# A change to a kernel

A Trainium2 kernel in Tile for eight cores. Each change is traced through the code before it is run; then its result is given, and at the end why.

## The inputs

From the reference program:

~~~python
kernel_name = 'mk_flamingo_gated_d1_seqx_r4_aeed24'
~~~

The reference program's inputs, by name, type and shape, before any split over the cores:

~~~text
x: bfloat16 [16, 256, 256]
ctx_1024: bfloat16 [16, 256, 256]
g_xattn: bfloat16 [1]
g_ffn: bfloat16 [1]
L0_xattn_w_q: bfloat16 [256, 256]
L0_xattn_b_q: bfloat16 [256]
L0_xattn_w_k: bfloat16 [256, 256]
L0_xattn_b_k: bfloat16 [256]
L0_xattn_w_v: bfloat16 [256, 256]
L0_xattn_b_v: bfloat16 [256]
L0_xattn_w_o: bfloat16 [256, 256]
L0_xattn_b_o: bfloat16 [256]
L0_ffn_conf_w: bfloat16 [8, 256]
L0_ffn_conf_b: bfloat16 [8]
L0_ffn_gate_w: bfloat16 [8, 1024, 256]
L0_ffn_up_w: bfloat16 [8, 1024, 256]
L0_ffn_down_w: bfloat16 [8, 256, 1024]
L0_ffn_wealth: bfloat16 [8]
~~~

## The kernel

This version passes the check below.

~~~python
import concourse.bass as bass
import concourse.tile as tile
from concourse import dve_ops, mybir
BF = mybir.dt.bfloat16
F32 = mybir.dt.float32
F16 = mybir.dt.float16
ENGS = [mybir.EngineType.PE, mybir.EngineType.Activation, mybir.EngineType.DVE]
I32 = mybir.dt.int32
U32 = mybir.dt.uint32
ALU = mybir.AluOpType
ACTF = mybir.ActivationFunctionType
AX = mybir.AxisListType
PSUM = bass.MemoryType.PSUM
GROUPS = [list(range(8))]
ALL8 = ("core_a", "core_b", "hbm")
def input_shard_spec():
    return {
        "x": (ALL8, None, None),
        "ctx_1024": (ALL8, None, None),
        "L0_ffn_gate_w": (None, ALL8, None),
        "L0_ffn_up_w": (None, ALL8, None),
        "L0_ffn_down_w": (None, None, ALL8),
    }
def kernel(tc, ins, outs):
    nc = tc.nc
    from contextlib import ExitStack
    with ExitStack() as es:
        sb = es.enter_context(tc.tile_pool(name="sb", bufs=1))
        wk = es.enter_context(tc.tile_pool(name="wk", bufs=2))
        es1 = es.enter_context(ExitStack())
        p1 = es1.enter_context(tc.tile_pool(name="p1", bufs=1))
        def row(ap):
            return ap.rearrange("(o n) -> o n", o=1)
        x_sb = sb.tile([128, 4, 256], BF, name="x_sb")
        ctx_sb = p1.tile([128, 4, 256], BF, name="ctx_sb")
        nc.sync.dma_start(out=x_sb[:], in_=ins["x"][:].rearrange("b (t p) d -> p (b t) d", p=128))
        nc.scalar.dma_start(out=ctx_sb[:], in_=ins["ctx_1024"][:].rearrange("b (t p) d -> p (b t) d", p=128))
        wnat = {}
        for i, n in enumerate(("q", "k", "v", "o")):
            wnat[n] = p1.tile([128, 2, 256], BF, name=f"wnat_{n}")
            eng = nc.sync if i % 2 == 0 else nc.scalar
            eng.dma_start(out=wnat[n][:], in_=ins[f"L0_xattn_w_{n}"][:].rearrange("(o p) d -> p o d", p=128))
        brow = {}
        for n in ("q", "k"):
            brow[n] = sb.tile([1, 16, 32], BF, name=f"brow_{n}")
            nc.vector.memset(brow[n][:], 0.0)
            if n == "k":
                nc.vector.memset(brow[n][:, :, 16:17], 1.0)
            nc.sync.dma_start(out=brow[n][:, :, 0:16], in_=row(ins[f"L0_xattn_b_{n}"][:]).rearrange("o (h d) -> o h d", d=16))
        for n in ("v", "o"):
            brow[n] = sb.tile([1, 256], BF, name=f"brow_{n}")
            nc.sync.dma_start(out=brow[n][:], in_=row(ins[f"L0_xattn_b_{n}"][:]))
        gate_sb = p1.tile([128, 8, 256], BF, name="gate_sb")
        up_sb = p1.tile([128, 8, 256], BF, name="up_sb")
        down_sb = p1.tile([128, 8, 2, 128], BF, name="down_sb")
        nc.sync.dma_start(out=gate_sb[:], in_=ins["L0_ffn_gate_w"][:].rearrange("e p d -> p e d"))
        nc.scalar.dma_start(out=up_sb[:], in_=ins["L0_ffn_up_w"][:].rearrange("e p d -> p e d"))
        nc.sync.dma_start(out=down_sb[:], in_=ins["L0_ffn_down_w"][:].rearrange("e (o p) i -> p e o i", p=128))
        misc = sb.tile([1, 32], BF, name="misc")
        nc.sync.dma_start(out=misc[:, 0:1], in_=row(ins["g_xattn"][:]))
        nc.sync.dma_start(out=misc[:, 1:2], in_=row(ins["g_ffn"][:]))
        nc.sync.dma_start(out=misc[:, 8:16], in_=row(ins["L0_ffn_conf_b"][:]))
        nc.sync.dma_start(out=misc[:, 16:24], in_=row(ins["L0_ffn_wealth"][:]))
        conf_sb = sb.tile([8, 256], BF, name="conf_sb")
        nc.sync.dma_start(out=conf_sb[:], in_=ins["L0_ffn_conf_w"][:])
        identf = sb.tile([128, 128], F32, name="identf")
        ident = sb.tile([128, 128], BF, name="ident")
        nc.gpsimd.memset(identf[:], 0.0)
        nc.gpsimd.affine_select(out=identf[:], in_=identf[:], compare_op=ALU.not_equal, fill=1.0, base=0, pattern=[[-1, 128]], channel_multiplier=1)
        nc.vector.tensor_copy(out=ident[:], in_=identf[:])
        ones = sb.tile([1, 256], BF, name="ones")
        nc.vector.memset(ones[:], 1.0)
        onesf = sb.tile([1, 128], F32, name="onesf")
        nc.vector.memset(onesf[:], 1.0)
        miscf = sb.tile([1, 32], F32, name="miscf")
        nc.vector.tensor_copy(out=miscf[:, 0:2], in_=misc[:, 0:2])
        nc.vector.tensor_copy(out=miscf[:, 8:24], in_=misc[:, 8:24])
        zeros = sb.tile([1, 512], BF, name="zeros")
        nc.gpsimd.memset(zeros[:], 0.0)
        mhalf = sb.tile([128, 1], F32, name="mhalf")
        nc.vector.memset(mhalf[:], -0.5)
        iota8 = sb.tile([128, 4, 2, 8], F32, name="iota8")
        nc.gpsimd.iota(iota8[:], pattern=[[0, 4], [0, 2], [1, 8]], base=0, channel_multiplier=0, allow_small_or_imprecise_dtypes=True)
        slots = sb.tile([128, 1024], F16, name="slots")
        nc.gpsimd.iota(slots[:], pattern=[[1, 1024]], base=1, channel_multiplier=0, allow_small_or_imprecise_dtypes=True)
        onesb = sb.tile([128, 128], BF, name="onesb")
        nc.gpsimd.memset(onesb[:], 1.0)
        tri = sb.tile([128, 128], BF, name="tri")
        nc.gpsimd.affine_select(out=tri[:], in_=onesb[:], compare_op=ALU.is_gt, fill=0.0, base=0, pattern=[[1, 128]], channel_multiplier=-1)
        all_w = [sb.tile([128, 8, 1536], BF, name=f"all_w{k}") for k in range(4)]
        with tc.tile_pool(name="ps1", bufs=1, space=PSUM) as ps:
            def pE():
                return ps.tile([128, 1024], F32, name="pE", tag="E", bufs=2)
            def pM(shape=(128, 512), dt=F32):
                return ps.tile(list(shape), dt, name="pM", tag="M", bufs=2)
            def pA(shape, dt=F32):
                return ps.tile(list(shape), dt, name="pA", tag="A", bufs=1)
            def pT(shape, dt=BF):
                return ps.tile(list(shape), dt, name="pT", tag="T", bufs=1)
            wT = {}
            for n in ("q", "k", "v", "o"):
                pt = pM((128, 2, 256), BF)
                for ib in range(2):
                    for ob in range(2):
                        nc.tensor.transpose(pt[:, ib, ob * 128:(ob + 1) * 128], wnat[n][:, ob, ib * 128:(ib + 1) * 128], ident[:])
                if n in ("q", "k"):
                    wT[n] = sb.tile([128, 2, 16, 32], BF, name=f"wT_{n}")
                    nc.gpsimd.memset(wT[n][:], 0.0)
                    nc.vector.tensor_copy(out=wT[n][:, :, :, 0:16], in_=pt[:].rearrange("p i (h d) -> p i h d", d=16))
                else:
                    wT[n] = sb.tile([128, 2, 256], BF, name=f"wT_{n}")
                    nc.vector.tensor_copy(out=wT[n][:], in_=pt[:])
            gps = pT((128, 2), F32)
            nc.tensor.matmul(gps[:], lhsT=onesf[:], rhs=miscf[:, 0:2], start=True, stop=True)
            tg = sb.tile([128, 2], F32, name="tg")
            nc.scalar.activation(out=tg[:], in_=gps[:], func=ACTF.Tanh)
            def layernorm(src_tile, t, dst):
                st = wk.tile([128, 6], F32, name="ln_st", tag="ln_st")
                mv = wk.tile([128, 2], F32, name="ln_mv", tag="ln_mv")
                rs = wk.tile([128, 1], F32, name="ln_rs", tag="ln_rs")
                nc.vector.bn_stats(out=st[:], in_=src_tile[:, t, :])
                nc.vector.bn_aggr(out=mv[:], in_=st[:])
                nc.vector.tensor_scalar(rs[:], mv[:, 1:2], 1e-5, None, ALU.add)
                nc.gpsimd.tensor_tensor(out=rs[:], in0=rs[:], in1=mhalf[:], op=ALU.pow)
                nc.vector.tensor_scalar(dst, src_tile[:, t, :], mv[:, 0:1], rs[:], ALU.subtract, ALU.mult)
            xn = sb.tile([128, 4, 256], BF, name="xn")
            xnT, ctxT, qp, kp, va = [], [], [], [], []
            for b in range(2):
                pt = pM((128, 2, 256), BF)
                for qt in range(2):
                    layernorm(x_sb, 2 * b + qt, xn[:, 2 * b + qt, :])
                    for ib in range(2):
                        nc.tensor.transpose(pt[:, ib, qt * 128:(qt + 1) * 128], xn[:, 2 * b + qt, ib * 128:(ib + 1) * 128], ident[:])
                xt = p1.tile([128, 2, 256], BF, name=f"xnT{b}")
                nc.scalar.copy(out=xt[:], in_=pt[:])
                pt = pM((128, 2, 256), BF)
                for qt in range(2):
                    for ib in range(2):
                        nc.tensor.transpose(pt[:, ib, qt * 128:(qt + 1) * 128], ctx_sb[:, 2 * b + qt, ib * 128:(ib + 1) * 128], ident[:])
                ct = p1.tile([128, 2, 256], BF, name=f"ctxT{b}")
                nc.vector.tensor_copy(out=ct[:], in_=pt[:])
                def proj(n, src):
                    pe = pE()
                    for g in range(4):
                        o = pe[:, g * 256:(g + 1) * 256]
                        for ib in range(2):
                            nc.tensor.matmul(o, lhsT=wT[n][:, ib, g * 4:(g + 1) * 4, :].rearrange("p h d -> p (h d)"), rhs=src[:, ib, :], start=(ib == 0), stop=False)
                        nc.tensor.matmul(o, lhsT=brow[n][:, g * 4:(g + 1) * 4, :].rearrange("p h d -> p (h d)"), rhs=ones[:], start=False, stop=True)
                    return pe
                pe = proj("q", xt)
                q = p1.tile([128, 4, 256], BF, name=f"qp{b}")
                nc.scalar.activation(out=q[:].rearrange("p g n -> p (g n)"), in_=pe[:], func=ACTF.Copy, scale=0.25)
                pe = proj("k", ct)
                k = p1.tile([128, 4, 256], BF, name=f"kp{b}")
                nc.vector.tensor_copy(out=k[:].rearrange("p g n -> p (g n)"), in_=pe[:])
                v = p1.tile([128, 2, 16, 17], BF, name=f"va{b}")
                nc.gpsimd.memset(v[:, :, :, 16:17], 1.0)
                pv = pM((128, 2, 256))
                for kt in range(2):
                    for ib in range(2):
                        nc.tensor.matmul(pv[:, kt, :], lhsT=ct[:, ib, kt * 128:(kt + 1) * 128], rhs=wT["v"][:, ib, :], start=(ib == 0), stop=False)
                    nc.tensor.matmul(pv[:, kt, :], lhsT=ones[:, 0:128], rhs=brow["v"][:], start=False, stop=True)
                nc.scalar.copy(out=v[:, :, :, 0:16], in_=pv[:].rearrange("p t (h d) -> p t h d", d=16))
                xnT.append(xt); ctxT.append(ct); qp.append(q); kp.append(k); va.append(v)
            my_w = [p1.tile([128, 1536], BF, name=f"my_w{k}") for k in range(4)]
            for e in range(8):
                pt = pM((128, 768), BF)
                for ib in range(2):
                    nc.tensor.transpose(pt[:, ib * 128:(ib + 1) * 128], gate_sb[:, e, ib * 128:(ib + 1) * 128], ident[:])
                    nc.tensor.transpose(pt[:, 256 + ib * 128:256 + (ib + 1) * 128], up_sb[:, e, ib * 128:(ib + 1) * 128], ident[:])
                    nc.tensor.transpose(pt[:, 512 + ib * 128:512 + (ib + 1) * 128], down_sb[:, e, ib, :], ident[:])
                nc.vector.tensor_copy(out=my_w[e // 2][:, (e % 2) * 768:(e % 2 + 1) * 768], in_=pt[:])
            with tc.collective(replica_groups=GROUPS, shared_outs=[w[:] for w in all_w], sems=4) as cc:
                for k in range(4):
                    inc = cc.remote_dma_broadcast_einops(all_w[k][:], my_w[k][:], remote_sem=cc.sems[k], repeat="R p f -> S p R f")
                    cc.wait_inc(cc.sems[k], inc, acquire=[all_w[k][:]])
            x1 = sb.tile([128, 4, 256], F32, name="x1")
            for b in range(2):
                mpad = p1.tile([128, 2, 16, 32], BF, name=f"mpad{b}")
                nc.gpsimd.memset(mpad[:], 0.0)
                att = p1.tile([128, 2, 256], BF, name=f"att{b}")
                for g in range(4):
                    for j in range(4):
                        h = g * 4 + j
                        pm = pM((128, 2, 256))
                        r = slice(32 * j, 32 * j + 32)
                        for qt in range(2):
                            nc.tensor.matmul(pm[:, qt, :], lhsT=qp[b][r, g, qt * 128:(qt + 1) * 128], rhs=kp[b][r, g, :], start=True, stop=True)
                        nc.vector.tensor_reduce(out=mpad[:, :, h, 16:17].rearrange("p t o -> p (t o)"), in_=pm[:], axis=AX.X, op=ALU.max, negate=True)
                    mt = pT((128, 256))
                    for qt in range(2):
                        nc.tensor.transpose(mt[:, qt * 128:(qt + 1) * 128], mpad[:, qt, g * 4:(g + 1) * 4, :].rearrange("p h d -> p (h d)"), ident[:])
                    qa = wk.tile([128, 256], BF, name="qa", tag="qa")
                    nc.vector.tensor_tensor(out=qa[:], in0=mt[:], in1=qp[b][:, g, :], op=ALU.add)
                    pa = pA((128, 2, 4, 17))
                    for jp in range(2):
                        pe = pE()
                        pev = pe[:].rearrange("p (j k q) -> p j k q", j=2, k=2)
                        for jj in range(2):
                            r = slice(32 * (2 * jp + jj), 32 * (2 * jp + jj) + 32)
                            for kb in range(2):
                                nc.tensor.matmul(pev[:, jj, kb, :], lhsT=kp[b][r, g, kb * 128:(kb + 1) * 128], rhs=qa[r, :], start=True, stop=True)
                        pt_ = wk.tile([128, 2, 2, 256], BF, name="pexp", tag="pexp", bufs=3)
                        nc.scalar.activation(out=pt_[:].rearrange("p j k q -> p (j k q)"), in_=pe[:], func=ACTF.Exp)
                        for jj in range(2):
                            j = 2 * jp + jj
                            for qt in range(2):
                                for kb in range(2):
                                    nc.tensor.matmul(pa[:, qt, j, :], lhsT=pt_[:, jj, kb, qt * 128:(qt + 1) * 128], rhs=va[b][:, kb, g * 4 + j, :], start=(kb == 0), stop=(kb == 1))
                    rc = wk.tile([128, 2, 4, 1], F32, name="rc", tag="rc")
                    nc.vector.reciprocal(out=rc[:], in_=pa[:, :, :, 16:17])
                    for qt in range(2):
                        nc.vector.tensor_tensor(
                            out=att[:, qt, g * 64:(g + 1) * 64].rearrange("p (h d) -> p h d", d=16),
                            in0=pa[:, qt, :, 0:16], in1=rc[:, qt].to_broadcast([128, 4, 16]), op=ALU.mult)
                pt = pM((128, 2, 256), BF)
                for qt in range(2):
                    for ib in range(2):
                        nc.tensor.transpose(pt[:, ib, qt * 128:(qt + 1) * 128], att[:, qt, ib * 128:(ib + 1) * 128], ident[:])
                aT = wk.tile([128, 2, 256], BF, name="aT", tag="aT")
                nc.scalar.copy(out=aT[:], in_=pt[:])
                po = pM((128, 2, 256))
                for qt in range(2):
                    for ib in range(2):
                        nc.tensor.matmul(po[:, qt, :], lhsT=aT[:, ib, qt * 128:(qt + 1) * 128], rhs=wT["o"][:, ib, :], start=(ib == 0), stop=False)
                    nc.tensor.matmul(po[:, qt, :], lhsT=ones[:, 0:128], rhs=brow["o"][:], start=False, stop=True)
                nc.vector.scalar_tensor_tensor(out=x1[:, 2 * b:2 * b + 2, :], in0=po[:], scalar=tg[:, 0:1], in1=x_sb[:, 2 * b:2 * b + 2, :], op0=ALU.mult, op1=ALU.add)
            xf = p1.tile([128, 4, 256], F32, name="xf")
            xb = sb.tile([128, 4, 256], BF, name="xb")
            xTf = p1.tile([128, 2, 512], F32, name="xTf")
            for t in range(4):
                layernorm(x1, t, xf[:, t, :])
                nc.scalar.copy(out=xb[:, t, :], in_=xf[:, t, :])
                pt = pM((128, 2, 128))
                for ib in range(2):
                    nc.tensor.transpose(pt[:, ib, :], xf[:, t, ib * 128:(ib + 1) * 128], identf[:])
                nc.vector.tensor_copy(out=xTf[:, :, t * 128:(t + 1) * 128], in_=pt[:])
            conf_f = sb.tile([8, 256], F32, name="conf_f")
            nc.vector.tensor_copy(out=conf_f[:], in_=conf_sb[:])
            pc = pT((128, 2, 8), F32)
            for ib in range(2):
                nc.tensor.transpose(pc[:, ib, :], conf_f[:, ib * 128:(ib + 1) * 128], identf[0:8, 0:8])
            confT = sb.tile([128, 2, 8], F32, name="confT")
            nc.vector.tensor_copy(out=confT[:], in_=pc[:])
            pw = pT((128, 8), F32)
            nc.tensor.matmul(pw[:], lhsT=onesf[:], rhs=miscf[:, 16:24], start=True, stop=True)
            wealth = sb.tile([128, 8], F32, name="wealth")
            nc.vector.tensor_copy(out=wealth[:], in_=pw[:])
            pl = pA((128, 4, 8))
            for t in range(4):
                for ib in range(2):
                    nc.tensor.matmul(pl[:, t, :], lhsT=xTf[:, ib, t * 128:(t + 1) * 128], rhs=confT[:, ib, :], start=(ib == 0), stop=False)
                nc.tensor.matmul(pl[:, t, :], lhsT=onesf[:], rhs=miscf[:, 8:16], start=False, stop=True)
            bids = sb.tile([128, 4, 8], F32, name="bids")
            nc.scalar.activation(out=bids[:], in_=pl[:], func=ACTF.Tanh, scale=0.5)
            nc.vector.tensor_scalar(bids[:], bids[:], 0.5, 0.5, ALU.mult, ALU.add)
            nc.vector.tensor_tensor(out=bids[:], in0=bids[:], in1=wealth[:].rearrange("p (o e) -> p o e", o=1).to_broadcast([128, 4, 8]), op=ALU.mult)
            top = sb.tile([128, 4, 8], F32, name="top")
            idx = sb.tile([128, 4, 8], U32, name="idx")
            for t in range(4):
                nc.vector.max(out=top[:, t, :], in_=bids[:, t, :])
                nc.vector.max_index(out=idx[:, t, :], in_max=top[:, t, :], in_values=bids[:, t, :])
            dw = sb.tile([128, 4, 1], F32, name="dw")
            w12 = sb.tile([128, 4, 2], F32, name="w12")
            nc.vector.tensor_tensor(out=dw[:], in0=top[:, :, 1:2], in1=top[:, :, 0:1], op=ALU.subtract)
            nc.scalar.activation(out=dw[:], in_=dw[:], func=ACTF.Exp)
            idxf = sb.tile([128, 4, 2, 1], F32, name="idxf")
            nc.vector.tensor_copy(out=idxf[:], in_=idx[:, :, 0:2].rearrange("p t (k o) -> p t k o", o=1))
            oh = sb.tile([128, 4, 2, 8], BF, name="oh")
            nc.vector.tensor_tensor(out=oh[:], in0=iota8[:], in1=idxf[:].to_broadcast([128, 4, 2, 8]), op=ALU.is_equal)
            sel = sb.tile([128, 4, 8], BF, name="sel")
            nc.vector.tensor_tensor(out=sel[:], in0=oh[:, :, 0, :], in1=oh[:, :, 1, :], op=ALU.add)
            before = sb.tile([128, 4, 8], BF, name="before")
            pre = sb.tile([128, 4, 16], BF, name="pre")
            to = sb.tile([128, 2, 8], BF, name="to")
            nc.gpsimd.memset(before[:, 0, :], 0.0)
            nc.gpsimd.memset(pre[:], 0.0)
            for t in range(3):
                nc.vector.tensor_tensor(out=before[:, t + 1, :], in0=before[:, t, :], in1=sel[:, t, :], op=ALU.add)
            nc.vector.tensor_tensor(out=to[:, 0, :], in0=before[:, 3, :], in1=sel[:, 3, :], op=ALU.add)
            nc.vector.tensor_tensor(out=pre[:, 0, 8:16], in0=before[:, 3, :], in1=sel[:, 3, :], op=ALU.add)
            nc.vector.tensor_tensor(out=pre[:, 1, 8:16], in0=pre[:, 0, 7:15], in1=pre[:, 0, 6:14], op=ALU.add)
            nc.vector.tensor_tensor(out=pre[:, 2, 8:16], in0=pre[:, 1, 8:16], in1=pre[:, 1, 6:14], op=ALU.add)
            nc.vector.tensor_tensor(out=to[:, 1, :], in0=pre[:, 2, 8:16], in1=pre[:, 2, 4:12], op=ALU.add)
            pns = pT((128, 16), F32)
            nc.tensor.matmul(pns[:], lhsT=onesb[:], rhs=to[:].rearrange("p a e -> p (a e)"), start=True, stop=True)
            prk = pA((128, 4, 8))
            nc.tensor.matmul(prk[:].rearrange("p t e -> p (t e)"), lhsT=tri[:], rhs=sel[:].rearrange("p t e -> p (t e)"), start=True, stop=False)
            nc.tensor.matmul(prk[:].rearrange("p t e -> p (t e)"), lhsT=onesb[:], rhs=before[:].rearrange("p t e -> p (t e)"), start=False, stop=True)
            ns = sb.tile([128, 16], I32, name="ns")
            nc.vector.tensor_scalar(ns[:, 0:8], pns[:, 0:8], 1.0, None, ALU.max)
            nc.vector.tensor_copy(out=ns[:, 8:16], in_=pns[:, 8:16])
            rk = sb.tile([128, 4, 8], F32, name="rk")
            nc.vector.scalar_tensor_tensor(out=rk[:], in0=prk[:], scalar=1.0, in1=sel[:], op0=ALU.add, op1=ALU.mult)
            base = sb.tile([128, 1, 8], F32, name="base")
            nc.vector.tensor_copy(out=base[:, 0, :], in_=pns[:, 8:16])
            place = sb.tile([128, 4, 1, 8], F32, name="place")
            nc.vector.tensor_tensor(out=place[:, :, 0, :], in0=rk[:], in1=base[:].to_broadcast([128, 4, 8]), op=ALU.add)
            prod = sb.tile([128, 4, 2, 8], F32, name="prod")
            pos = sb.tile([128, 4, 2], F32, name="pos")
            nc.vector.tensor_tensor(out=prod[:], in0=oh[:], in1=place[:].to_broadcast([128, 4, 2, 8]), op=ALU.mult)
            nc.vector.tensor_reduce(out=pos[:], in_=prod[:], axis=AX.X, op=ALU.add)
            nc.vector.tensor_scalar(w12[:, :, 0:1], dw[:], 1.0, None, ALU.add)
            nc.vector.reciprocal(out=w12[:, :, 0:1], in_=w12[:, :, 0:1])
            nc.vector.tensor_tensor(out=w12[:, :, 1:2], in0=dw[:], in1=w12[:, :, 0:1], op=ALU.mult)
            nc.vector.tensor_scalar(w12[:], w12[:], tg[:, 1:2], None, ALU.mult)
        es1.close()
        p2 = es.enter_context(tc.tile_pool(name="p2", bufs=1, reuse_waits="tile"))
        w2 = es.enter_context(tc.tile_pool(name="w2", bufs=2, reuse_waits="tile"))
        order = es.enter_context(tc.manual_schedule(engines=set(ENGS)))
        why = "counts of 512 tokens, clamped to 1 or more, and their prefix sums"
        def load(i, lim, engines):
            return list(nc.values_load_multi_w_load_instructions(ns[0:1, 4 * i:4 * i + 4], engines=engines, min_val=lim[0], max_val=lim[1], skip_runtime_bounds_check_because=why)[1])
        num = load(0, (1, 512), ENGS) + load(1, (1, 512), ENGS)
        regs = {}
        for eng in (nc.vector, nc.tensor, nc.scalar):
            regs[eng] = [eng.shape_register(e) for e in range(8)]
            for e in range(0, 8, 4):
                eng.move_shape(regs[eng][e:e + 4], [[(1, num[e + i])] for i in range(4)])
        with tc.tile_pool(name="ps2", bufs=1, space=PSUM, reuse_waits="tile") as ps:
            ya = p2.tile([128, 1536], BF, name="ya")
            yb = p2.tile([128, 1536], BF, name="yb")
            picks, xgs = {}, {}
            yps = ps.tile([128, 2, 512], F32, name="yps", tag="y", bufs=1)
            for ob in range(2):
                nc.tensor.matmul(yps[:, ob, :], lhsT=zeros[:, 0:128], rhs=zeros[:], start=True, stop=True)
            def shaped(ap, eng, e):
                return ap.shape_from_register(regs[eng][e])
            def mark(e):
                picks[e] = w2.tile([128, 4, 512], BF, name="picks", tag="picks")
                for t in range(4):
                    nc.vector.tensor_scalar(shaped(picks[e][:, t, :], nc.vector, e), shaped(slots[:, 0:512], nc.vector, e), rk[:, t, e:e + 1], None, ALU.is_equal)
            def gather(e):
                px = [ps.tile([128, 512], F32, name="px", tag=tg_, bufs=3) for tg_ in "gu"]
                for t in range(4):
                    for ib in range(2):
                        nc.tensor.matmul(shaped(px[ib][:], nc.tensor, e), lhsT=xb[:, t, ib * 128:(ib + 1) * 128], rhs=shaped(picks[e][:, t, :], nc.tensor, e), start=(t == 0), stop=(t == 3))
                xgs[e] = w2.tile([128, 2, 512], BF, name="xg", tag="xg")
                nc.scalar.activation(out=shaped(xgs[e][:, 0, :], nc.scalar, e), in_=shaped(px[0][:], nc.scalar, e), func=ACTF.Copy)
                nc.vector.tensor_copy(out=shaped(xgs[e][:, 1, :], nc.vector, e), in_=shaped(px[1][:], nc.vector, e))
            wsel = p2.tile([128, 4, 1024], BF, name="wsel")
            wselT = p2.tile([128, 8, 512], BF, name="wselT")
            def weigh(t):
                half = w2.tile([128, 2, 1024], BF, name="half", tag="half", bufs=2)
                for k in range(2):
                    nc.gpsimd.tensor_scalar(half[:, k, :], slots[:], pos[:, t, k:k + 1], w12[:, t, k:k + 1], ALU.is_equal, ALU.mult)
                nc.gpsimd.tensor_tensor(out=wsel[:, t, :], in0=half[:, 0, :], in1=half[:, 1, :], op=ALU.add)
            def turn(c):
                pt = ps.tile([128, 512], BF, name="pwT", tag="g", bufs=3)
                for t in range(4):
                    nc.tensor.transpose(pt[:, t * 128:(t + 1) * 128], wsel[:, t, c * 128:(c + 1) * 128], ident[:])
                nc.scalar.copy(out=wselT[:, c, :], in_=pt[:])
            mark(0)
            off = load(2, (0, 1024), ENGS[1:]) + load(3, (0, 1024), ENGS[1:])
            gather(0)
            for t in range(4):
                weigh(t)
            pend = []
            def down(e, r, h):
                k, eo = e // 2, (e % 2) * 768
                for ob in range(2):
                    nc.tensor.matmul(shaped(yps[:, ob, :], nc.tensor, e), lhsT=all_w[k][:, r, eo + 512 + ob * 128:eo + 512 + (ob + 1) * 128], rhs=shaped(h[:], nc.tensor, e), start=(r == 0), stop=(r == 7))
                if r == 7:
                    nc.scalar.copy(out=ya[:, bass.ds(off[e], 512)], in_=yps[:, 0, :])
                    nc.vector.tensor_copy(out=yb[:, bass.ds(off[e], 512)], in_=yps[:, 1, :])
            for e in range(8):
                k, eo = e // 2, (e % 2) * 768
                for r in range(8):
                    pg = ps.tile([128, 512], F32, name="pg", tag="g", bufs=3)
                    pu = ps.tile([128, 512], F32, name="pu", tag="u", bufs=3)
                    for ib in range(2):
                        nc.tensor.matmul(shaped(pg[:], nc.tensor, e), lhsT=all_w[k][:, r, eo + ib * 128:eo + (ib + 1) * 128], rhs=shaped(xgs[e][:, ib, :], nc.tensor, e), start=(ib == 0), stop=(ib == 1))
                    for ib in range(2):
                        nc.tensor.matmul(shaped(pu[:], nc.tensor, e), lhsT=all_w[k][:, r, eo + 256 + ib * 128:eo + 256 + (ib + 1) * 128], rhs=shaped(xgs[e][:, ib, :], nc.tensor, e), start=(ib == 0), stop=(ib == 1))
                    sg = w2.tile([128, 512], BF, name="sg", tag="sg", bufs=4)
                    nc.scalar.activation(out=shaped(sg[:], nc.scalar, e), in_=shaped(pg[:], nc.scalar, e), func=ACTF.Silu)
                    h = w2.tile([128, 512], BF, name="h", tag="h", bufs=6)
                    nc.vector.custom_op(dve_ops.TENSOR_MUL_SAT, out=shaped(h[:], nc.vector, e), in0=shaped(pu[:], nc.vector, e), in1=shaped(sg[:], nc.vector, e), s0=3e38, s1=-3e38)
                    pend.append((e, r, h))
                    keep = {2: 3, 3: 4, 4: 3}.get(r, 2)
                    while len(pend) > keep:
                        down(*pend.pop(0))
                    if r == 2 and e < 7:
                        mark(e + 1)
                    if r == 5 and e < 7:
                        gather(e + 1)
                    if e == 7:
                        turn(r)
            while pend:
                down(*pend.pop(0))
            yn = p2.tile([128, 8, 2, 128], BF, name="yn")
            for c in range(8):
                pt = ps.tile([128, 2, 128], BF, name="pyn", tag="gu"[c % 2], bufs=3)
                for ob, y in enumerate((ya, yb)):
                    nc.tensor.transpose(pt[:, ob, :], y[:, c * 128:(c + 1) * 128], ident[:])
                if c % 2:
                    nc.scalar.copy(out=yn[:, c], in_=pt[:])
                else:
                    nc.vector.tensor_copy(out=yn[:, c], in_=pt[:])
            res = p2.tile([128, 4, 256], BF, name="res")
            for t in range(4):
                po = ps.tile([128, 256], F32, name="po", tag="gu"[t % 2], bufs=3)
                for c in range(8):
                    nc.tensor.matmul(po[:], lhsT=wselT[:, c, t * 128:(t + 1) * 128], rhs=yn[:, c].rearrange("p o d -> p (o d)"), start=(c == 0), stop=(c == 7))
                nc.vector.tensor_tensor(out=res[:, t, :], in0=po[:], in1=x1[:, t, :], op=ALU.add)
            every = p2.tile([128, 8, 1024], BF, name="every")
            with tc.collective(replica_groups=GROUPS, shared_outs=[every[:]], sems=1) as cc:
                inc = cc.remote_dma_broadcast_einops(every[:], res[:].rearrange("p t d -> p (t d)"), remote_sem=cc.sems[0], repeat="R p f -> S p R f")
                cc.wait_inc(cc.sems[0], inc, acquire=[every[:]])
            ov = outs[0][:].rearrange("(r b) (t p) d -> p r (b t) d", r=8, p=128)
            for r in range(8):
                eng = nc.sync if r % 2 == 0 else nc.scalar
                eng.dma_start(out=ov[:, r], in_=every[:, r, :].rearrange("p (t d) -> p t d", d=256))
~~~

## The check

Each version is built for the chip and then run in the instruction-level simulator with its race detector on. The run must end, and the outputs must be finite and agree with the reference within bounds. A version can fail by a data race, a semaphore race, a deadlock, NaN or inf, wrong values, a read of memory that it has not written, or a refusal by the build. The simulator fills memory that was never written with NaN and refuses most reads of bytes that still belong to an earlier tile. Tile gives a tile its slot at its first write; tiles of one tag take their slots in the order in which the code first writes them, while other ready work may be reordered; a deadlock over slots is found when the kernel is built.

## Change 1, to the kernel above

~~~diff
--- before.py
+++ after.py
@@ -282,6 +282,8 @@
             nc.vector.tensor_tensor(out=pre[:, 1, 8:16], in0=pre[:, 0, 7:15], in1=pre[:, 0, 6:14], op=ALU.add)
             nc.vector.tensor_tensor(out=pre[:, 2, 8:16], in0=pre[:, 1, 8:16], in1=pre[:, 1, 6:14], op=ALU.add)
             nc.vector.tensor_tensor(out=to[:, 1, :], in0=pre[:, 2, 8:16], in1=pre[:, 2, 4:12], op=ALU.add)
+            warm = sb.tile([128, 1], F32, name="warm")
+            nc.scalar.activation(out=warm[:], in_=dw[:, 0, :], func=ACTF.Silu)
             pns = pT((128, 16), F32)
             nc.tensor.matmul(pns[:], lhsT=onesb[:], rhs=to[:].rearrange("p a e -> p (a e)"), start=True, stop=True)
             prk = pA((128, 4, 8))
@@ -320,6 +322,10 @@
         with tc.tile_pool(name="ps2", bufs=1, space=PSUM, reuse_waits="tile") as ps:
             ya = p2.tile([128, 1536], BF, name="ya")
             yb = p2.tile([128, 1536], BF, name="yb")
+            yes = []
+            for i in range(2):
+                yes.append(p2.tile([128, 2, 512], BF, name=f"ye{i}"))
+                nc.gpsimd.memset(yes[i][:], 0.0)
             picks, xgs = {}, {}
             yps = ps.tile([128, 2, 512], F32, name="yps", tag="y", bufs=1)
             for ob in range(2):
@@ -340,29 +346,37 @@
                 nc.vector.tensor_copy(out=shaped(xgs[e][:, 1, :], nc.vector, e), in_=shaped(px[1][:], nc.vector, e))
             wsel = p2.tile([128, 4, 1024], BF, name="wsel")
             wselT = p2.tile([128, 8, 512], BF, name="wselT")
-            def weigh(t):
-                half = w2.tile([128, 2, 1024], BF, name="half", tag="half", bufs=2)
-                for k in range(2):
-                    nc.gpsimd.tensor_scalar(half[:, k, :], slots[:], pos[:, t, k:k + 1], w12[:, t, k:k + 1], ALU.is_equal, ALU.mult)
-                nc.gpsimd.tensor_tensor(out=wsel[:, t, :], in0=half[:, 0, :], in1=half[:, 1, :], op=ALU.add)
+            halves = {}
+            def weigh(t, i):
+                if i == 0:
+                    halves[t] = w2.tile([128, 2, 1024], BF, name="half", tag="half", bufs=1)
+                half = halves[t]
+                if i < 2:
+                    nc.vector.tensor_scalar(half[:, i, :], slots[:], pos[:, t, i:i + 1], w12[:, t, i:i + 1], ALU.is_equal, ALU.mult)
+                else:
+                    nc.vector.tensor_tensor(out=wsel[:, t, :], in0=half[:, 0, :], in1=half[:, 1, :], op=ALU.add)
             def turn(c):
                 pt = ps.tile([128, 512], BF, name="pwT", tag="g", bufs=3)
                 for t in range(4):
                     nc.tensor.transpose(pt[:, t * 128:(t + 1) * 128], wsel[:, t, c * 128:(c + 1) * 128], ident[:])
-                nc.scalar.copy(out=wselT[:, c, :], in_=pt[:])
+                if c % 2:
+                    nc.scalar.copy(out=wselT[:, c, :], in_=pt[:])
+                else:
+                    nc.vector.tensor_copy(out=wselT[:, c, :], in_=pt[:])
             mark(0)
-            off = load(2, (0, 1024), ENGS[1:]) + load(3, (0, 1024), ENGS[1:])
+            off = load(2, (0, 1024), [mybir.EngineType.Pool]) + load(3, (0, 1024), [mybir.EngineType.Pool])
             gather(0)
-            for t in range(4):
-                weigh(t)
             pend = []
             def down(e, r, h):
                 k, eo = e // 2, (e % 2) * 768
                 for ob in range(2):
                     nc.tensor.matmul(shaped(yps[:, ob, :], nc.tensor, e), lhsT=all_w[k][:, r, eo + 512 + ob * 128:eo + 512 + (ob + 1) * 128], rhs=shaped(h[:], nc.tensor, e), start=(r == 0), stop=(r == 7))
                 if r == 7:
-                    nc.scalar.copy(out=ya[:, bass.ds(off[e], 512)], in_=yps[:, 0, :])
-                    nc.vector.tensor_copy(out=yb[:, bass.ds(off[e], 512)], in_=yps[:, 1, :])
+                    ye = yes[e % 2]
+                    nc.scalar.activation(out=shaped(ye[:, 0, :], nc.scalar, e), in_=shaped(yps[:, 0, :], nc.scalar, e), func=ACTF.Copy)
+                    nc.vector.tensor_copy(out=shaped(ye[:, 1, :], nc.vector, e), in_=shaped(yps[:, 1, :], nc.vector, e))
+                    nc.gpsimd.tensor_copy(out=ya[:, bass.ds(off[e], 512)], in_=ye[:, 0, :])
+                    nc.gpsimd.tensor_copy(out=yb[:, bass.ds(off[e], 512)], in_=ye[:, 1, :])
             for e in range(8):
                 k, eo = e // 2, (e % 2) * 768
                 for r in range(8):
@@ -384,8 +398,10 @@
                         mark(e + 1)
                     if r == 5 and e < 7:
                         gather(e + 1)
-                    if e == 7:
-                        turn(r)
+                    if e < 4 and r in (3, 5, 7):
+                        weigh(e, (r - 3) // 2)
+                    if e >= 4 and r in (3, 7):
+                        turn(2 * (e - 4) + r // 4)
             while pend:
                 down(*pend.pop(0))
             yn = p2.tile([128, 8, 2, 128], BF, name="yn")
~~~

### Trace

1. The diff, in order.
 - `warm` [128,1] F32 in `sb`, written by a ScalarE Silu of `dw[:, 0, :]`.
 - `yes`: `ye0`, `ye1` [128,2,512] BF in `p2`, zeroed on GpSimd.
 - `weigh(t, i)`: three parts on VectorE instead of GpSimd; tag `half` goes from bufs 2 to 1.
 - `turn(c)`: odd `c` evacuated by ScalarE, even `c` by VectorE; PSUM tag `g`.
 - `off` loaded on Pool only; the upfront `weigh` loop is gone.
 - `down` at r == 7: shaped evacuation of `yps` to `ye`, then GpSimd copies 512 columns into `ya`/`yb` at `off[e]`.
 - Loop: `weigh` at e<4, r 3/5/7; `turn` at e>=4, r 3/7.

2. `warm`. Its input `dw` was written by the subtract and then by the Exp. Shapes are [128,1] on both sides. `dw` lies in (0,1], so Silu is finite. Nobody reads `warm`. Later readers of `dw` only read it. The Trainium skill (ScalarE: Activation LUTs) puts the cost of a switch of sets at time, with loads placed by the compiler, so values are untouched. Closed.

3. Space, in bytes per partition with 32-byte padding.
 - `sb`: x_sb 2048, brow 3072, the constants from misc to tri 6368, all_w 98304, wT 6144, xn 2048, x1 4096, xb 2048, conf_f 1024, which makes 125152. Small tiles (tg, confT, wealth, bids, top, idx, dw, w12, idxf, oh, sel, before, pre, to, ns, rk, base, place, prod, pos) are 1664, giving 126816; `warm` 32 gives 126848.
 - `wk`: 192 + 1024 + 6144 + 2048 + 64 = 9472.
 - `p2`: ya+yb 6144, ye 4096, wsel 8192, wselT 8192, yn 4096, res 2048, every 16384 = 49152.
 - `w2`: picks 8192, xg 4096, half 4096, sg 4096, h 6144 = 26624.
 - Sum 212096 against about 212,800, so about 700 bytes remain. The `ye` bytes equal the removed `half` buffer, and the net growth is 32. In phase one `p1` is 59520, total 195840. It fits.

4. Is `ye` read unwritten? The GpSimd copy reads all 512 columns, but `out=shaped(ye[:, 0, :], ...)` writes only n. `nc.gpsimd.memset(yes[i][:], 0.0)` fills the whole tile beforehand. At e=0 with n=130, columns 130..511 are 0; at e=2 the columns past its own count may hold e=0's results, finite. The shaped read of `yps` covers the n columns that the matmuls of this expert wrote. Closed by the memset.

5. Does stale tail data survive in `ya`? Expert e writes off[e]..off[e]+511, and off[e+1] = off[e] + count ≤ off[e] + 512. The total of counts is 1024. With counts 130, 126, ...: e=0 writes 0..511, e=1 writes 130..641, and so on; e=7 starts at 1024 − count and covers up to 1023. Every column below 1024 is last written by its owner, provided the order holds, and no gap exists. A count of 0 is clamped to one column, whose pick is zero; its successor has the same offset and overwrites it. The farthest end is 1024 + 512 = 1536, the width of `ya`. In bounds.

6. Does the order of the Pool copies hold? Pool is outside `set(ENGS)`, so ready work may be reordered. The copies of e and e+1 write the same tile `ya`, a WAW that Tile tracks by access history. How it bounds a register-held offset is not printed. Moreover copy e+1 needs `ye` of e+1, which needs `yps` after its eight `down` steps, and those wait for e's evacuation; copy e is ready a whole expert earlier. On the chip, each Q7 core serves its own 16 partitions in both copies, so the overlapping writes stay on one core.

7. Reuse of `ye[e % 2]`. Expert 2 writes `ye0` from ScalarE and VectorE while Pool may still read it for expert 0. This is a WAR on one tile with a statically known extent, and Tile gives the wait. The Pool copies of e=0 depend on the memset, the two evacuations and the loaded offset; none of these lies behind expert 2. No cycle.

8. `off` on Pool. `ns` was written completely in phase one: columns 0:8 by `tensor_scalar`, 8:16 by `tensor_copy`. `load(2)` and `load(3)` read 8:12 and 12:16, hence eight values. `off[e]` is now used only in `nc.gpsimd.tensor_copy`, the engine that holds it; no ScalarE or VectorE use is left. Operands `ya`, `ye` are SBUF, so the rule that GpSimd cannot touch PSUM is met.

9. `weigh`. For e=0: r=3 gives i=0, r=5 i=1, r=7 i=2; e=3 ends at r=7. `half` has one slot: `weigh(1, 0)` first writes it after `weigh(0, 2)` has read it, both on VectorE in manual order, so the release comes before the request. Would VectorE miss the same-engine dependency? The skill's VectorE page says the drain does not make such a read safe; Tile tracks these edges and supplies the semaphore. Two pointer scalars `pos`, `w12` are both F32, as required. `slots` F16 holds integers to 1024 exactly. All inputs start at partition 0, so the quadrant hang does not arise.

10. `turn`. e=4: r=3 gives c=0, r=7 gives c=1; e=5: 2, 3; e=7: 6, 7. All eight chunks are written once. The first comes after `weigh(3, 2)`. `wselT` is read only after the loop.

11. Tag `g`, three slots, at e=4. Before `turn(0)` the holders are pg(1), pg(2), pg(3). pwT takes pg(1)'s slot, freed by the Silu of r=1, earlier on ScalarE. The VectorE copy follows h(3) and waits for PE transposes, which wait for the earlier Silu and `wsel`. pg(4) takes the slot of pg(2), pg(5) that of pg(3), and at r=5 `gather` takes px with pwT's slot, whose copy was issued long before. At r=7 pwT is read by ScalarE after Silu(7); then e+1's pg(0) takes an older slot. The last trip, c=7 at e=7 r=7, is followed by pending `down` steps, then `pyn` tiles. No wait points forward. PSUM banks: y 2, g 3, u 3 = 8, unchanged.

12. Removed waits. The upfront `weigh` ran on Pool; its consumers were `turn` at e=7. The new producers are tracked on the same tile `wsel`. `yps` release: `down(e+1, 0)` with start=True waits for both shaped evacuations. The final transposes read `ya`, `yb` columns 0..1023 after Pool's last copies, a tracked RAW.

13. Weighing. No fault was followed to the end. The riskiest access is the overlapping dynamic GpSimd write `ya[:, bass.ds(off[e], 512)]` outside the manual order, closed by the tracked WAW on `ya`. Next come the full read of `ye`, closed by its memset, and the space margin of about 700 bytes. The forecast is a pass.

Verdict before the run: it passes the check (chance of passing: 82 in 100).

### Result

The version passed the check.

## Why change 1 passed

A near version read memory that it had not written, or went out of bounds:

~~~text
concourse.bass_interp.WorkerFailure: Worker process crashed during simulation: 1 (exit code 1), 2 (exit code 1), 3 (exit code 1), 4 (exit code 1), 5 (exit code 1), 6 (exit code 1), 7 (exit code 1), 8 (exit code 1)
Worker 1 raised RuntimeError: Attempt to read data for sbuf tensor ye_1533 (id: 212) accessed memory that's potentially conflicting with
- ye_1285 (line 371, id: 172)
(The other workers' errors are in this exception's `raised`, and on stderr.)
~~~

From that version to this one:

~~~diff
--- before.py
+++ after.py
@@ -323,4 +323,8 @@
             ya = p2.tile([128, 1536], BF, name="ya")
             yb = p2.tile([128, 1536], BF, name="yb")
+            yes = []
+            for i in range(2):
+                yes.append(p2.tile([128, 2, 512], BF, name=f"ye{i}"))
+                nc.gpsimd.memset(yes[i][:], 0.0)
             picks, xgs = {}, {}
             yps = ps.tile([128, 2, 512], F32, name="yps", tag="y", bufs=1)
@@ -369,7 +373,5 @@
                     nc.tensor.matmul(shaped(yps[:, ob, :], nc.tensor, e), lhsT=all_w[k][:, r, eo + 512 + ob * 128:eo + 512 + (ob + 1) * 128], rhs=shaped(h[:], nc.tensor, e), start=(r == 0), stop=(r == 7))
                 if r == 7:
-                    ye = w2.tile([128, 2, 512], BF, name="ye", tag="ye")
-                    if e < 2:
-                        nc.gpsimd.memset(ye[:], 0.0)
+                    ye = yes[e % 2]
                     nc.scalar.activation(out=shaped(ye[:, 0, :], nc.scalar, e), in_=shaped(yps[:, 0, :], nc.scalar, e), func=ACTF.Copy)
                     nc.vector.tensor_copy(out=shaped(ye[:, 1, :], nc.vector, e), in_=shaped(yps[:, 1, :], nc.vector, e))
~~~

The place most likely to break is the Pool read `in_=ye[:, 0, :]`, which takes all 512 columns, while `shaped(ye[:, 0, :], nc.scalar, e)` writes only the expert's count. Both halves of `ye` have this gap. `nc.gpsimd.memset(yes[i][:], 0.0)` fills each tile once, and `ye = yes[e % 2]` keeps the same two tiles for all eight experts. The unwritten tail therefore holds zeros or an earlier expert's finite values, under the same tile.

The near version called `w2.tile(..., tag="ye")` for each expert and zeroed only `if e < 2`. The pool `w2` has `bufs=2`, so the third expert's tile must take a slot that an earlier `ye` tile held, and it gets no memset. Its tail then still belongs to the earlier tile, which fits "ye_1533 ... potentially conflicting with - ye_1285". The message names the tiles but not the experts. The deciding rule, from the stated check, is that most reads of bytes that still belong to an earlier tile are refused.

The before-kernel also read 512 columns, but from the single `yps`, filled by the matmuls on `zeros`.

The tails that reach `ya` and `yb` do no harm. The next offset is at most 512 further on, so later experts overwrite them, and what lies past column 1023 is not read.

On a chip. No chip run of this version is shown, and a pass in the simulator leaves that open.

The trace in hindsight. The forecast was right. Step 4 decided it, with the memset of whole tiles; it did not spell out that keeping one tile per parity is what avoids the ownership fault. Step 7 is false in "a WAR on one tile with a statically known extent": the Pool read is a fixed 512 columns, but the `shaped` writes have a register-held count of 1 to 512. Recounting step 3 gives 212096 bytes used and about 700 left. Step 6 rested partly on how Tile bounds a register-held offset, which is not printed; the pass settles that doubt for the simulator only.

To carry over. When a register-shaped write feeds a full-width read, check that the tail was filled under that same tile: a memset of the first round of a rotating tag does not cover the later tiles in its slots, while a fixed tile zeroed once does.
